# A change to a kernel

A Trainium2 kernel in raw Bass. Each change is traced through the code before it is run; then its result is given, and at the end why.

## The inputs

From the reference program:

~~~python
kernel_name = 'mk_metaformer_d1_conv_nchw256_r2_0886f8'
~~~

The reference program's inputs, by name, type and shape:

~~~text
x: float32 [16, 128, 32, 32]
L0_conv_w_qkv: float32 [768, 128]
L0_conv_w_out: float32 [128, 256]
L0_conv_b_out: float32 [128]
L0_ffn_Wr: float32 [128, 8]
L0_ffn_br: float32 [8]
L0_ffn_W1: float32 [8, 128, 128]
L0_ffn_b1: float32 [8, 128]
L0_ffn_g1: float32 [8, 128]
L0_ffn_be1: float32 [8, 128]
L0_ffn_m1: float32 [8, 128]
L0_ffn_v1: float32 [8, 128]
L0_ffn_W2: float32 [8, 128, 128]
L0_ffn_b2: float32 [8, 128]
L0_ffn_g2: float32 [8, 128]
L0_ffn_be2: float32 [8, 128]
L0_ffn_m2: float32 [8, 128]
L0_ffn_v2: float32 [8, 128]
L0_ffn_Wo: float32 [8, 128, 128]
L0_ffn_bo: float32 [8, 128]
~~~

## The kernel

This version passes the check below. Parts that the changes do not touch are left out, as marked.

~~~python
from contextlib import ExitStack
import numpy as np
import concourse.bass as bass
from concourse import mybir
F32 = mybir.dt.float32
F32R = mybir.dt.float32r
ALU = mybir.AluOpType
ACT = mybir.ActivationFunctionType
AX = mybir.AxisListType
IMAGES, C, SIDE = 16, 128, 32
PIXELS = SIDE * SIDE
CHUNKS = PIXELS // 128
HEADS, HEAD_DIM = 8, 32
LATENT = HEADS * HEAD_DIM
EXPERTS, HIDDEN = 8, 128
BANK = 512
LN_C_EPS, LN_T_EPS, BN_EPS = 1e-6, 1e-5, 1e-3
G1, V1, B1, M1, BE1, G2, V2, B2, M2, BE2 = range(10)
S1, T1, S2 = range(3)
MINUS_HALF, BN_EPS_K, ONE_C, MINUS_ONE = range(4)
CONSTANTS = {MINUS_HALF: -0.5, BN_EPS_K: BN_EPS, ONE_C: 1.0 / C, MINUS_ONE: -1.0}
TWO_MEAN, DIFFERENCE, SQUARES, BETWEEN, MINUS_MEAN, WITHIN, VARIANCE, RSTD, SHIFT = range(9)
def wait(engine, semaphore, count):
    if not isinstance(count, int) or count > 0:
        engine.wait_ge(semaphore, count)
def at(t, n):
    return isinstance(t, int) and t == n
def metaformer_kernel(nc, x, w_qkv, w_out, b_out, Wr, br, W1, W2, Wo, small, bo, ident_in, heads_in, out):
    SLOTS = IMAGES * EXPERTS
    L3_LAG = 4
    RING = 4
    SPREAD = 2
    BRIDGED = 4
    x1_dram = nc.dram_tensor("x1_scratch", [IMAGES, C, PIXELS], F32, kind="Internal").ap()
    xn2_dram = nc.dram_tensor("xn2_scratch", [IMAGES, C, PIXELS], F32, kind="Internal").ap()
    route_dram = nc.dram_tensor("route_scratch", [EXPERTS, PIXELS], F32, kind="Internal").ap()
    with ExitStack() as ctx:
        def sb(name, shape, dt=F32):
            return ctx.enter_context(nc.sbuf_tensor(name, shape, dt))
        def sem(name):
            return ctx.enter_context(nc.semaphore(name))
        psum = ctx.enter_context(nc.psum_tensor("psum", [128, 8, BANK], F32))
        def banks(first, n):
            return psum[:, first:first + n, :].rearrange("p b n -> p (b n)")
        w_hi = sb("w_hi", [128, 3, EXPERTS, 128], F32R)
# ... lines 46 to 56 left out
        def as_tokens(n):
            return route_all[:, n].rearrange("p (n c) -> p n c", n=CHUNKS)
# ... lines 59 to 90 left out
        mT_hi = sb("mT_hi", [C, C], F32R)
        mT_lo = sb("mT_lo", [C, C], F32R)
        xn2T = sb("xn2T", [128, CHUNKS, C])
        xn2 = [sb(f"xn2_{p}", [C, PIXELS]) for p in range(2)]
        st = [sb(f"st{k}", [128, CHUNKS, 6]) for k in range(2)]
        ln = [sb(f"ln{k}", [128, 9, CHUNKS]) for k in range(2)]
        p_tok, p_chan, p_k, p_e, p_g = banks(0, 2), banks(2, 2), banks(4, 2), banks(6, 1), banks(7, 1)
# ... lines 98 to 101 left out
        in_loaded = [sem(f"in_loaded{p}") for p in range(2)]
        res_loaded = [sem(f"res_loaded{p}") for p in range(2)]
        x1_stored = [sem(f"x1_stored{p}") for p in range(2)]
        xn2_stored = [sem(f"xn2_stored{p}") for p in range(2)]
        const_set = sem("const_set")
        wT_done, wk_hi_done, wT_moved = sem("wT_done"), sem("wk_hi_done"), sem("wT_moved")
        bn_step, cols_done, bcast_done, scaled = sem("bn_step"), sem("cols_done"), sem("bcast_done"), sem("scaled")
        shift_done, w1_shifted, w_hi_done, w_split = sem("shift_done"), sem("w1_shifted"), sem("w_hi_done"), sem("w_split")
        k_done, ctx_done, tx_done, y_done = sem("k_done"), sem("ctx_done"), sem("tx_done"), sem("y_done")
        m_done, mx_done, e_done, g_done = sem("m_done"), sem("mx_done"), sem("e_done"), sem("g_done")
        xnt_done, x1t_done, xn2t_done = sem("xnt_done"), sem("x1t_done"), sem("xn2t_done")
        xn2_moved, exp_done, m_hi_done = sem("xn2_moved"), sem("exp_done"), sem("m_hi_done")
        e_moved, xn_hi_done = sem("e_moved"), sem("xn_hi_done")
        copy1_done, copy2_done = sem("copy1_done"), sem("copy2_done")
        g_moved, max_done, negmax_done, ctx_moved = sem("g_moved"), sem("max_done"), sem("negmax_done"), sem("ctx_moved")
        rsum_done, y_moved, stats1_done, m_lo_done = sem("rsum_done"), sem("y_moved"), sem("stats1_done"), sem("m_lo_done")
        x1_done, xn_lo_done, stats2_done, norm2_first = sem("x1_done"), sem("xn_lo_done"), sem("stats2_done"), sem("norm2_first")
# ... lines 119 to 124 left out
        ln_done = [sem(f"ln_done{k}") for k in range(2)]
        norm1_done, norm2_last, feat_done = sem("norm1_done"), sem("norm2_last"), sem("feat_done")
        def rounds(engine, step):
            def valid(t):
                return dict(s=t + 2 < IMAGES, a=0 <= t + 1 < IMAGES, b=0 <= t < IMAGES, c=0 <= t - 1 < IMAGES,
                            f=0 <= t - 2 < IMAGES, d=0 <= t - 3 < IMAGES)
            for t in range(-2, 5):
                step(t, t % 2, **valid(t))
            with engine.Fori(0, (IMAGES - 8) // 2) as i:
                for t in (5, 6):
                    step(2 * i + t, t % 2, s=True, a=True, b=True, c=True, f=True, d=True)
            for t in range(IMAGES - 3, IMAGES):
                step(t, t % 2, **valid(t))
        def x1_tokens(image):
            return xT if at(image, IMAGES - 1) else x1T
        def norm1_split(image):
            return 5 if at(image, 0) else 0
        def norm2_split(image):
            return 5 if isinstance(image, int) and image >= IMAGES - 3 else 3
        def last_round(step, t):
            step(t, t % 2, s=False, a=False, b=False, c=t == IMAGES, f=t <= IMAGES + 1, d=True)
# ... lines 146 to 155 left out
        xs_in = [sb(f"xs_in{p}", [C, PIXELS]) for p in range(2)]
# ... lines 157 to 166 left out
        xs_loaded = [sem(f"xs_loaded{p}") for p in range(2)]
# ... lines 168 to 171 left out
        turned, feat_moved, logits_done, step_done = sem("turned"), sem("feat_moved"), sem("logits_done"), sem("step_done")
# ... lines 173 to 181 left out
        def slots(engine, slot):
            period = 2 * EXPERTS
            first = L3_LAG + EXPERTS
            for s in range(BRIDGED, first):
                slot(s, s, s // EXPERTS)
            trips = (SLOTS - first) // period
            with engine.Fori(0, trips) as i:
                for k in range(first, first + period):
                    slot(period * i + k, k % period, 2 * i + k // EXPERTS)
            for s in range(first + trips * period, SLOTS + L3_LAG):
                slot(s, s % period, s // EXPERTS)
        def exists(s):
            return not isinstance(s, int) or 0 <= s < SLOTS
        block = ctx.enter_context(nc.Block())
        @block.sync
        def _(sp):
# ... lines 198 to 207 left out
            sp.dma_start(br_sb[:], br).then_inc(expert_w, 16)
            for k, w in enumerate((W1, W2, Wo)):
                sp.dma_start(w_raw[:, k], w.rearrange("e c h -> c e h")).then_inc(expert_w, 16)
            def step(t, p, s, a, b, c, f, d):
                q = 1 - p
                if not isinstance(t, int) or -1 <= t < IMAGES - 3:
                    sp.wait_ge(tx_done, t + 2)
                    sp.dma_start(x_in[q], x[t + 3]).then_inc(in_loaded[q], 16)
                if at(t, IMAGES - 2):
                    for r in range(2):
                        sp.wait_ge(xn2_stored[r], 16)
                        sp.dma_start(xs_in[r][:], xn2_dram[r]).then_inc(xs_loaded[r], 16)
                if b:
                    if not isinstance(t, int) or t >= 2:
                        sp.wait_ge(x1t_done, t - 1)
                        sp.wait_ge(x1_stored[p], 8 * t - 8 * p)
                    sp.dma_start(x_res[p][:], x[t]).then_inc(res_loaded[p], 16)
                if d:
                    sp.wait_ge(xn2_moved, t - 2)
                    sp.dma_start(xn2_dram[t - 3], xn2[q][:]).then_inc(xn2_stored[q], 16)
                if c:
                    sp.wait_ge(x1_done, t)
                    sp.dma_start(x1_dram[t - 1], x_res[q][:]).then_inc(x1_stored[q], 16)
            rounds(sp, step)
            for t in range(IMAGES, IMAGES + 3):
# ... lines 233 to 236 left out
            for e in range(SPREAD, EXPERTS):
                sp.dma_start(route_all[:, e, :], route_dram[e:e + 1, :].to_broadcast([128, PIXELS])).then_inc(route_loaded[e], 16)
            for p in range(2):
                sp.wait_ge(x1_stored[p], 16 * (IMAGES // 2))
                sp.wait_ge(xn2_stored[p], 16 * (IMAGES // 2))
                sp.wait_ge(x1t_done, IMAGES)
                sp.dma_start(x_res[p][:], x1_dram[p]).then_inc(x1_loaded[p], 16)
            def load(b, p):
                sp.wait_ge(xs_lo_done, b - 1)
                sp.wait_ge(xs_hi_done, b - 1)
                sp.dma_start(xs_in[p][:], xn2_dram[b]).then_inc(xs_loaded[p], 16)
                sp.wait_ge(out_done, b - 1)
                sp.dma_start(out[b - 2], x_res[p][:]).then_inc(out_stored[p], 16)
                sp.wait_ge(out_stored[p], 8 * b - 8 * p)
                sp.dma_start(x_res[p][:], x1_dram[b]).then_inc(x1_loaded[p], 16)
            with sp.Fori(0, IMAGES // 2 - 1) as i:
                for p in range(2):
# ... lines 254 to 264 left out
        def _(pe):
            pe.wait_ge(ident_loaded, 16)
            def step(t, p, s, a, b, c, f, d):
# ... lines 268 to 282 left out
                    else:
                        pe.wait_ge(copy2_done, t - 2)
                    turn(p_tok, lambda n: x_res[p][:, 128 * n:128 * (n + 1)]).then_inc(x1t_done, 1)
                if d:
                    pe.wait_ge(norm2_first, t - 2)
                    pe.wait_ge(norm2_last, t - 2)
                    wait(pe, xn2_moved, t - 3)
                    turn(p_chan, lambda n: xn2T[:, n, :]).then_inc(xn2t_done, 1)
                if c:
                    pe.wait_ge(ctx_moved, t)
# ... lines 293 to 297 left out
                if at(t, IMAGES):
                    pe.wait_ge(exp_done, 2 * IMAGES)
                    layer1(0, 0, 0)
                if c:
# ... lines 302 to 323 left out
                    mm.then_inc(wT_done, 1)
                if c:
                    pe.wait_ge(m_lo_done, t)
                    wait(pe, xn2_moved, t - 2)
                    for n in range(2):
                        px = slice(BANK * n, BANK * (n + 1))
                        pe.matmul(p_chan[:, px], mT_hi[:], xn_hi[q][:, px], start=True, stop=False)
# ... lines 331 to 353 left out
            def spread_scales(dst, col):
                for e in range(EXPERTS):
                    mm = pe.transpose(dst[:, 128 * e:128 * (e + 1)], cols[:, col, e:e + 1].to_broadcast([128, 128]), ident[:])
                mm.then_inc(bcast_done, 1)
            def shift_weights():
                pe.wait_ge(scaled, 2)
                for e in range(EXPERTS):
                    pe.matmul(p_late[:, 128 * e:128 * (e + 1)], minus_mean[:], w_raw[:, 0, e, :], start=True, stop=False)
                    mm = pe.matmul(p_late[:, 128 * e:128 * (e + 1)], cols[:, T1, e:e + 1].to_broadcast([128, 128]), ident[:],
                                   start=False, stop=True)
                mm.then_inc(shift_done, 1)
            def shifts_through_wo():
                pe.wait_ge(t2_ready, 1)
                for e in range(EXPERTS):
                    mm = pe.matmul(p_g[0:EXPERTS, 256:384], t2_diag[:].rearrange("p e f -> p (e f)")[:, 8 * e:8 * (e + 1)],
                                   w_raw[:, 2, e, :], start=e == 0, stop=e == EXPERTS - 1)
                mm.then_inc(wo_t2_done, 1)
            def turn(dst, chunk):
                return turn_part(dst, 128, chunk)
            def turn_part(dst, rows, chunk):
                for n in range(CHUNKS):
                    mm = pe.transpose(dst[0:rows, 128 * n:128 * (n + 1)], chunk(n), ident[:])
                return mm
            def k_half(t, p, j):
                half = slice(128 * j, 128 * (j + 1))
                if j == 0:
                    pe.wait_ge(xn_lo_done, t + 1)
                wait(pe, exp_done, 2 * t + j)
                for n in range(2):
                    px = slice(BANK * n, BANK * (n + 1))
                    for w, xs in ((wkT_hi, xn_hi), (wkT_lo, xn_hi), (wkT_hi, xn_lo)):
                        mm = pe.matmul(p_k[:, px], w[:, half], xs[p][:, px],
                                       start=w is wkT_hi and xs is xn_hi, stop=xs is xn_lo)
                    mm.then_inc(k_done, 1)
            def turn_e(t, j, h):
                if h == 0:
                    pe.wait_ge(exp_done, 2 * t + j + 1)
                if isinstance(t, int) and t == j == h == 0:
                    pe.wait_ge(w1_shifted, 1)
                wait(pe, e_moved, 4 * t + 2 * j + h)
                for n in range(4):
                    chunk = 4 * h + n
                    mm = pe.transpose(p_e[:, 128 * n:128 * (n + 1)], ek[j][:, 128 * chunk:128 * (chunk + 1)], ident[:])
                mm.then_inc(e_done, 1)
            def add_g(t, p, j, h):
                pe.wait_ge(e_moved, 4 * t + 2 * j + h + 1)
                if isinstance(t, int) and t == j == h == 0:
                    pe.wait_ge(bo_full_done, 1)
                for n in range(4):
                    chunk = 4 * h + n
                    mm = pe.matmul(p_g[:, 128 * j:128 * (j + 1)], xnT[p][:, chunk, :], ekT[j][:, chunk, :],
                                   start=chunk == 0, stop=chunk == CHUNKS - 1)
                if (j, h) == (1, 1):
                    mm.then_inc(g_done, 1)
            def layer(dst, which, e, hi, lo, first, last):
                for w, part in ((w_hi, hi), (w_lo, hi), (w_hi, lo)):
                    for n in range(2):
                        px = slice(BANK * n, BANK * (n + 1))
                        mm = pe.matmul(dst[:, px], w[:, which, e, :], part[:, px],
                                       start=first and w is w_hi and part is hi, stop=last and part is lo, skip_group_check=True)
                return mm
            def layer1(s, k, image):
                e, p = k % EXPERTS, k // EXPERTS
                if e == 0:
                    pe.wait_ge(xs_lo_done, image + 1)
                wait(pe, h1_lo_done, s - 1)
                layer(z1[k % 2], 0, e, xs_hi[p], xs_lo[p], True, True).then_inc(l1_done, 1)
            def layer2(s, k):
                pe.wait_ge(h1_lo_done, s + 1)
                if isinstance(s, int) and s <= 2:
                    wait(pe, z2_moved, s)
                else:
                    pe.wait_ge(h2w_done, s)
                layer(z2, 1, k % EXPERTS, h1_hi[k % 2], h1_lo[k % 2], True, True).then_inc(l2_done, 1)
# ... lines 428 to 448 left out
            layer2(0, 0)
            layer1(2, 2, 0)
            pe.wait_ge(feat_done, IMAGES - 1)
            pe.wait_ge(xn2_moved, IMAGES - 1)
            turn(p_chan, lambda n: feat[:, n, :]).then_inc(turned, 1)
            pe.wait_ge(feat_most_moved, 1)
            last_round(step, IMAGES + 2)
            layer2(1, 1)
            pe.wait_ge(h1_lo_done, 3)
            pe.wait_ge(feat_moved, 1)
            for n in range(CHUNKS):
                mm = pe.matmul(z1[0][:, EXPERTS * n:EXPERTS * (n + 1)], featT[:, 128 * n:128 * (n + 1)], wr_sb[:], start=True, stop=True)
            mm.then_inc(logits_done, 1)
            layer1(3, 3, 0)
            pe.wait_ge(xn2_moved, IMAGES)
            pe.wait_ge(route_done, 1)
            turn_part(y, EXPERTS, lambda n: route[:, n, :]).then_inc(routeT_done, 1)
            turn(z1[0], lambda n: route[:, n, 0:1].to_broadcast([128, 128])).then_inc(spread, 1)
            layer2(2, 2)
            pe.wait_ge(routeT_moved, 1)
            turn(y, lambda n: route[:, n, 1:2].to_broadcast([128, 128])).then_inc(spread, 1)
            pe.wait_ge(spread_moved[1], 1)
            for n in range(2):
                mm = pe.matmul(y[:, BANK * n:BANK * (n + 1)], bo_full[:], routeT[:, BANK * n:BANK * (n + 1)], start=True, stop=True)
            mm.then_inc(bias_done, 1)
            pe.wait_ge(spread_moved[0], 1)
            def slot(s, k, image):
                if exists(s):
                    layer1(s, k, image)
                if exists(s - 1):
                    layer2(s - 1, k - 1)
                if exists(s - L3_LAG):
                    layer3(s, k, image)
            slots(pe, slot)
        @block.scalar
        def _(act):
            def expert_weights_high(k):
                nc.scalar.copy(w_hi[:, k].rearrange("p e h -> p (e h)"),
                               w_raw[:, k].rearrange("p e h -> p (e h)")).then_inc(w_hi_done, 1)
            def step(t, p, s, a, b, c, f, d):
                q = 1 - p
                if at(t, -1):
                    act.wait_ge(expert_w, 6 * 16)
                    expert_weights_high(2)
                if at(t, 0):
                    act.wait_ge(scaled, 2)
                    expert_weights_high(1)
                if c:
                    act.wait_ge(g_done, t)
                    wait(act, ctx_done, t - 1)
                    nc.scalar.copy(gT[:], p_g[:, 0:LATENT]).then_inc(g_moved, 1)
                if b:
                    exp_half(t, p, 0)
                if at(t, 0):
                    act.wait_ge(w1_shifted, 1)
                    expert_weights_high(0)
                if f:
                    act.wait_ge(x1t_done, t - 1)
                    if x1_tokens(t - 2) is x1T:
                        wait(act, norm2_first, t - 2)
                        wait(act, norm2_last, t - 2)
                    else:
                        act.wait_ge(norm1_done, IMAGES)
                    nc.scalar.copy(x1_tokens(t - 2)[:], p_tok).then_inc(copy2_done, 1)
                if d:
                    act.wait_ge(xn2t_done, t - 2)
                    if not isinstance(t, int) or t >= 5:
                        act.wait_ge(xn2_stored[q], 8 * t - 24 - 8 * q)
                    nc.scalar.activation(xn2[q][:], p_chan, ACT.Copy, bias=1.0).then_inc(xn2_moved, 1)
                if c:
                    act.wait_ge(m_done, t)
                    wait(act, mx_done, t - 1)
                    nc.scalar.copy(mT_hi[:], p_g[:, 256:384]).then_inc(m_hi_done, 1)
                if b:
                    move_e(t, 0, 0)
                    exp_half(t, p, 1)
                if s:
                    act.wait_ge(tx_done, t + 3)
                    wait(act, norm1_done, t + 2)
                    if at(t, -1):
                        act.wait_ge(norm1_first, 1)
                    nc.scalar.copy(xT[:], p_tok).then_inc(copy1_done, 1)
                if at(t, -2):
                    act.wait_ge(wT_done, 1)
                    nc.scalar.copy(wkT_hi[:], p_chan[:, 0:LATENT]).then_inc(wk_hi_done, 1)
                if at(t, IMAGES - 1):
                    act.wait_ge(xs_loaded[0], 16)
                    nc.scalar.copy(xs_hi[0][:], xs_in[0][:]).then_inc(xs_hi_done, 1)
                if b:
                    move_e(t, 0, 1)
                    move_e(t, 1, 0)
                if a:
                    act.wait_ge(xnt_done, t + 2)
                    wait(act, mx_done, t)
                    nc.scalar.copy(xn_hi[q][:], p_chan).then_inc(xn_hi_done, 1)
                if b:
                    move_e(t, 1, 1)
            def move_e(t, j, h):
                act.wait_ge(e_done, 4 * t + 2 * j + h + 1)
                wait(act, g_done, t)
                nc.scalar.copy(ekT[j][:, 4 * h:4 * h + 4, :].rearrange("p n d -> p (n d)"), p_e).then_inc(e_moved, 1)
            def exp_half(t, p, j):
                act.wait_ge(negmax_done, 2 * t + j + 1)
                wait(act, e_done, 4 * t + 2 * j - 2)
                if j == 0:
                    wait(act, rsum_done, t - 1)
                nc.scalar.activation(ek[j], p_k, ACT.Exp, bias=negmax[:, j:j + 1],
                                     accum_out=sums[p][:, j:j + 1]).then_inc(exp_done, 1)
            def h1_high(s, k):
                r = k % 2
                act.wait_ge(l1_done, s + 1)
                wait(act, l2_done, s - 1)
                nc.scalar.activation(h1_hi[r][:], z1[r], ACT.Relu).then_inc(h1_hi_done, 1)
            def z2_out(s):
                act.wait_ge(l2_done, s + 1)
                nc.scalar.copy(z2_early[s][:], z2).then_inc(z2_moved, 1)
            def h2_high(s, k):
                r = k % RING
                act.wait_ge(h2w_done, s + 1)
                wait(act, l3_done, s - RING + 1)
                nc.scalar.copy(h2_hi[r][:], h2w[r]).then_inc(h2_hi_done, 1)
# ... lines 570 to 575 left out
            act.wait_ge(turned, 1)
            nc.scalar.mul(feat_most[:], p_chan, 1.0 / IMAGES).then_inc(feat_most_moved, 1)
            h1_high(2, 2)
            act.wait_ge(feat_moved, 1)
            last_round(step, IMAGES + 2)
            z2_out(1)
            act.wait_ge(step_done, 3)
# ... lines 583 to 594 left out
            def slot(s, k, image):
                if exists(s):
                    h1_high(s, k)
                if exists(s - 2):
                    h2_high(s - 2, k - 2)
                if k % EXPERTS == 4 and exists(s + EXPERTS):
                    p = 1 - k // EXPERTS
                    act.wait_ge(xs_loaded[p], 8 * image + (16 if p else 24))
                    wait(act, l1_done, s - 4)
                    nc.scalar.copy(xs_hi[p][:], xs_in[p][:]).then_inc(xs_hi_done, 1)
            slots(act, slot)
        @block.vector
        def _(dve):
            flat = [w_raw[:, k].rearrange("p e h -> p (e h)") for k in range(3)]
            def low_part(k, count):
                dve.wait_ge(w_hi_done, count)
                nc.vector.tensor_tensor(w_lo[:, k].rearrange("p e h -> p (e h)"), flat[k],
                                        w_hi[:, k].rearrange("p e h -> p (e h)").bitcast(F32), ALU.subtract).then_inc(w_split, 1)
            def step(t, p, s, a, b, c, f, d):
                q = 1 - p
                if at(t, -1):
                    dve.wait_ge(ln_done[0], 1)
                    for n in range(norm1_split(0)):
                        ins = nc.vector.tensor_scalar(xnT[0][:, n, :], xT[:, n, :], ln[0][:, RSTD, n:n + 1],
# ... lines 619 to 621 left out
                    for k, scales in enumerate((p_k, p_late)):
                        dve.wait_ge(bcast_done, k + 1)
                        nc.vector.tensor_tensor(flat[k], flat[k], scales, ALU.mult).then_inc(scaled, 1)
                if d:
                    dve.wait_ge(ln_done[1], t - 2)
                    wait(dve, xn2t_done, t - 3)
                    wait(dve, feat_done, t - 3)
                    for n in range(norm2_split(t - 3)):
                        ins = nc.vector.tensor_scalar(xn2T[:, n, :], x1_tokens(t - 3)[:, n, :], ln[1][:, RSTD, n:n + 1],
                                                      ln[1][:, SHIFT, n:n + 1], ALU.mult, ALU.add)
                    ins.then_inc(norm2_first, 1)
                if at(t, IMAGES + 1):
                    h1_low(0, 0)
                if b:
                    head_max(t, 0)
                if at(t, 0):
# ... lines 638 to 640 left out
                    dve.wait_ge(scaled, 1)
                    nc.vector.tensor_tensor(flat[0], flat[0], p_late, ALU.add).then_inc(w1_shifted, 1)
                if c:
                    dve.wait_ge(ctx_done, t)
# ... lines 645 to 670 left out
                if c:
                    dve.wait_ge(mx_done, t)
                    dve.wait_ge(res_loaded[q], 8 * t + (0 if q else 8))
                    nc.vector.scalar_tensor_tensor(out=x_res[q][:], in0=p_chan, scalar=bout_sb[:, 0:1], in1=x_res[q][:],
                                                   op0=ALU.add, op1=ALU.add).then_inc(x1_done, 1)
                if f and b:
                    statistics(1, t - 2, LN_T_EPS)
                if s and b:
                    halves(0, xT, t + 2)
                if a:
                    dve.wait_ge(xn_hi_done, t + 2)
                    nc.vector.tensor_tensor(xn_lo[q][:], p_chan, xn_hi[q][:].bitcast(F32), ALU.subtract).then_inc(xn_lo_done, 1)
                if s and not b:
                    halves(0, xT, t + 2)
                if s:
                    statistics(0, t + 2, LN_C_EPS)
                if at(t, 0):
                    low_part(0, 3)
                if at(t, -2):
                    dve.wait_ge(wk_hi_done, 1)
                    nc.vector.tensor_tensor(wkT_lo[:], p_chan[:, 0:LATENT], wkT_hi[:].bitcast(F32), ALU.subtract)
                    nc.vector.tensor_copy(wvT[:], p_chan[:, LATENT:2 * LATENT])
                    nc.vector.tensor_copy(woutT[:].rearrange("p j c -> p (j c)"), p_chan[:, BANK:BANK + LATENT]).then_inc(wT_moved, 1)
            def halves(k, tokens, image):
                dve.wait_ge((copy1_done, copy2_done)[k], image + 1)
                for n in range(CHUNKS):
                    ins = nc.vector.bn_stats(st[k][:, n, :], tokens[:, n, :])
                ins.then_inc(stats_done[k], 1)
            def statistics(k, image, eps):
                h, o = st[k], ln[k]
                dve.wait_ge(stats_done[k], image + 1)
                wait(dve, ln_done[k], image)
                nc.vector.tensor_tensor(o[:, TWO_MEAN], h[:, :, 1], h[:, :, 4], ALU.add)
                nc.vector.tensor_tensor(o[:, DIFFERENCE], h[:, :, 1], h[:, :, 4], ALU.subtract)
                nc.vector.tensor_tensor(o[:, SQUARES], h[:, :, 2], h[:, :, 5], ALU.add).then_inc(sums_done[k], 1)
                dve.wait_ge(sums_done[k], image + 1)
                nc.vector.scalar_tensor_tensor(out=o[:, BETWEEN], in0=o[:, DIFFERENCE], scalar=0.25, in1=o[:, DIFFERENCE],
                                               op0=ALU.mult, op1=ALU.mult)
                nc.vector.tensor_scalar(o[:, MINUS_MEAN], o[:, TWO_MEAN], -0.5, None, ALU.mult)
                nc.vector.tensor_scalar(o[:, WITHIN], o[:, SQUARES], 1.0 / C, eps, ALU.mult, ALU.add).then_inc(terms_done[k], 1)
                dve.wait_ge(terms_done[k], image + 1)
                nc.vector.tensor_tensor(o[:, VARIANCE], o[:, WITHIN], o[:, BETWEEN], ALU.add).then_inc(var_done[k], 1)
            def head_max(t, j):
                for n in range(2):
                    dve.wait_ge(k_done, 4 * t + 2 * j + n + 1)
                    nc.vector.tensor_reduce(rawmax[:, j, n:n + 1], p_k[:, BANK * n:BANK * (n + 1)], AX.X, ALU.max).then_inc(max_done, 1)
                dve.wait_ge(max_done, 4 * t + 2 * j + 2)
                wait(dve, exp_done, 2 * t + j - 1)
                nc.vector.tensor_scalar(negmax[:, j:j + 1], rawmax[:, j, 0:1], rawmax[:, j, 1:2], -1.0,
                                        ALU.max, ALU.mult).then_inc(negmax_done, 1)
            def h1_low(s, k):
                r = k % 2
                dve.wait_ge(h1_hi_done, s + 1)
                nc.vector.scalar_tensor_tensor(out=h1_lo[r][:], in0=z1[r], scalar=0.0, in1=h1_hi[r][:].bitcast(F32),
                                               op0=ALU.max, op1=ALU.subtract).then_inc(h1_lo_done, 1)
            def weigh(s, k):
                e = k % EXPERTS
                z = z2
                if isinstance(s, int) and s < 2:
                    dve.wait_ge(z2_moved, s + 1)
                    z = z2_early[s][:]
                else:
                    dve.wait_ge(l2_done, s + 1)
                if isinstance(s, int) and s < EXPERTS:
                    dve.wait_ge(*((spread_moved[s], 1) if s < SPREAD else (route_loaded[s], 16)))
                wait(dve, h2_hi_done, s - RING + 1)
                wait(dve, h2_lo_done, s - RING + 1)
                nc.vector.scalar_tensor_tensor(out=h2w[k % RING], in0=z, scalar=minus_t2[:, e:e + 1], in1=route_all[:, e, :],
                                               op0=ALU.max, op1=ALU.mult).then_inc(h2w_done, 1)
            def finish(b, p):
                dve.wait_ge(l3_done, EXPERTS * (b + 1))
                dve.wait_ge(x1_biased, b + 1)
                nc.vector.tensor_tensor(x_res[p][:], y, x_res[p][:], ALU.add).then_inc(out_done, 1)
            rounds(dve, step)
            last_round(step, IMAGES)
            last_round(step, IMAGES + 1)
            h1_low(1, 1)
            last_round(step, IMAGES + 2)
            h1_low(2, 2)
            dve.wait_ge(xn2t_done, IMAGES)
            dve.wait_ge(feat_most_moved, 1)
            nc.vector.scalar_tensor_tensor(out=featT, in0=p_chan, scalar=1.0 / IMAGES, in1=feat_most[:],
                                           op0=ALU.mult, op1=ALU.add).then_inc(feat_moved, 1)
            dve.wait_ge(logits_done, 1)
            nc.vector.tensor_tensor(logits[:], z1[0][:, 0:CHUNKS * EXPERTS].rearrange("p (n e) -> p n e", e=EXPERTS),
                                    br_sb[:].unsqueeze(1).to_broadcast([128, CHUNKS, EXPERTS]), ALU.add).then_inc(step_done, 1)
            dve.wait_ge(step_done, 1)
            nc.vector.tensor_reduce(top[:], logits[:], AX.X, ALU.max).then_inc(step_done, 1)
# ... lines 759 to 761 left out
            dve.wait_ge(grown_done, 1)
            nc.vector.tensor_reduce(total[:], grown[:], AX.X, ALU.add).then_inc(step_done, 1)
            dve.wait_ge(step_done, 4)
            nc.vector.reciprocal(share[:], total[:]).then_inc(step_done, 1)
            dve.wait_ge(step_done, 5)
            nc.vector.tensor_tensor(route[:], grown[:], share[:].unsqueeze(2).to_broadcast([128, CHUNKS, EXPERTS]),
                                    ALU.mult).then_inc(route_done, 1)
            h1_low(3, 3)
            weigh(0, 0)
            weigh(1, 1)
            weigh(2, 2)
            def slot(s, k, image):
                if k % EXPERTS == L3_LAG and exists(s - EXPERTS):
                    finish(image - 1, 1 - k // EXPERTS)
                if exists(s):
                    h1_low(s, k)
                if exists(s - 1):
                    weigh(s - 1, k - 1)
            slots(dve, slot)
            dve.wait_ge(x1_biased, IMAGES)
            for n in range(2):
                dve.wait_ge(l3_done, SLOTS + n)
                px = slice(BANK * n, BANK * (n + 1))
                nc.vector.tensor_tensor(x_res[1][:, px], y[:, px], x_res[1][:, px], ALU.add).then_inc(last_done, 1)
        @block.gpsimd
        def _(pool):
# ... lines 788 to 790 left out
            for k, value in CONSTANTS.items():
                nc.gpsimd.memset(const[:, k], value).then_inc(const_set, 1)
            pool.wait_ge(const_set, 3 + len(CONSTANTS))
            steps = [0]
            def bn(ins):
                steps[0] += 1
                ins.then_inc(bn_step, 1)
                pool.wait_ge(bn_step, steps[0])
            pool.wait_ge(small_loaded, 16)
            for k, (g, v, b, m, be, s) in enumerate(((G1, V1, B1, M1, BE1, S1), (G2, V2, B2, M2, BE2, S2))):
# ... lines 801 to 808 left out
                else:
                    nc.gpsimd.tensor_tensor(t2[:], bn_tmp[:, k], small_sb[:, be], ALU.add).then_inc(cols_done, 1)
            pool.wait_ge(cols_done, 1)
            nc.gpsimd.tensor_tensor(minus_t2[:], t2[:], const[:, MINUS_ONE], ALU.mult)
            nc.gpsimd.tensor_copy(t2_diag[:, :, 0], t2[:]).then_inc(t2_ready, 1)
            def statistics(k, image):
                o = ln[k]
                pool.wait_ge(var_done[k], image + 1)
                nc.gpsimd.tensor_tensor(o[:, RSTD], o[:, VARIANCE], const[:, MINUS_HALF], ALU.pow).then_inc(rstd_done[k], 1)
                pool.wait_ge(rstd_done[k], image + 1)
                nc.gpsimd.tensor_tensor(o[:, SHIFT], o[:, MINUS_MEAN], o[:, RSTD], ALU.mult).then_inc(ln_done[k], 1)
            def norm(k, dst, src, chunks, done):
                nc.gpsimd.tensor_tensor(ln_wait[:], const[:, ONE_C], const[:, ONE_C], ALU.add)
                for n in chunks:
                    ins = nc.gpsimd.tensor_scalar(dst[:, n, :], src[:, n, :], ln[k][:, RSTD, n:n + 1], ln[k][:, SHIFT, n:n + 1],
                                                  ALU.mult, ALU.add)
                ins.then_inc(done, 1)
            def split_low(b, p):
                pool.wait_ge(xs_hi_done, b + 1)
                nc.gpsimd.tensor_tensor(xs_lo[p][:], xs_in[p][:], xs_hi[p][:].bitcast(F32), ALU.subtract).then_inc(xs_lo_done, 1)
            def h2_low(s, k):
                r = k % RING
                pool.wait_ge(h2_hi_done, s + 1)
                nc.gpsimd.tensor_tensor(h2_lo[r][:], h2w[r], h2_hi[r][:].bitcast(F32), ALU.subtract).then_inc(h2_lo_done, 1)
            def step(t, p, s, a, b, c, f, d):
                q = 1 - p
                if a:
                    pool.wait_ge(ln_done[0], t + 2)
                    wait(pool, g_done, t)
                    norm(0, xnT[q], xT, range(norm1_split(t + 1), CHUNKS), norm1_done)
                if d and (not isinstance(t, int) or t < IMAGES + 2):
                    pool.wait_ge(norm2_first, t - 2)
                    pool.wait_ge(norm2_last, t - 2)
                    wait(pool, feat_done, t - 3)
                    nc.gpsimd.tensor_tensor(feat[:], feat[:], xn2T[:], ALU.add).then_inc(feat_done, 1)
                if at(t, IMAGES - 1):
                    split_low(0, 0)
                if f:
                    statistics(1, t - 2)
                    pool.wait_ge(ln_done[1], t - 1)
                    wait(pool, xn2t_done, t - 2)
                    wait(pool, feat_done, t - 2)
                    norm(1, xn2T, x1_tokens(t - 2), range(norm2_split(t - 2), CHUNKS), norm2_last)
                if s:
                    wait(pool, norm1_done, t + 2)
                    statistics(0, t + 2)
            rounds(pool, step)
            def bias_x1(b, p):
                pool.wait_ge(x1_loaded[p], 8 * b + (8 if p else 16))
                nc.gpsimd.tensor_tensor(x_res[p][:], x_res[p][:], bias_out, ALU.add).then_inc(x1_biased, 1)
            for t in range(IMAGES, IMAGES + 3):
                last_round(step, t)
            h2_low(0, 0)
            h2_low(1, 1)
            pool.wait_ge(bias_moved, 1)
            bias_x1(0, 0)
            def slot(s, k, image):
                if exists(s - 2):
                    h2_low(s - 2, k - 2)
                if k % EXPERTS == 5 and exists(s + EXPERTS):
                    split_low(image + 1, 1 - k // EXPERTS)
                if k % EXPERTS == 1 and exists(s):
                    bias_x1(image, k // EXPERTS)
            slots(pool, slot)
def kernel(x, L0_conv_w_qkv, L0_conv_w_out, L0_conv_b_out, L0_ffn_Wr, L0_ffn_br, L0_ffn_W1, L0_ffn_b1, L0_ffn_g1,
# ... lines 874 to 897 left out
    args = [nc.dram_tensor(name, a.shape, F32, kind="ExternalInput").ap() for name, a in arrays.items()]
    out = nc.dram_tensor("out_0", [IMAGES, C, PIXELS], F32, kind="ExternalOutput").ap()
# ... lines 900 to 903 left out
~~~

## The check

Each version is built for the chip and then run in the instruction-level simulator with its race detector on. The run must end, and the outputs must be finite and agree with the reference within bounds. A version can fail by a data race, a semaphore race, a deadlock, NaN or inf, wrong values, a read of memory that it has not written, or a refusal by the build. The simulator fills memory that was never written with NaN and refuses most reads of bytes that still belong to an earlier tile. The race detector takes semaphore waits and drains, with what follows from them, as order. Queue order serves between TensorE's matmuls and transposes, except in the row-tile case below; on another engine it does not order a compute instruction's write after an earlier compute instruction's read, whatever the distance. It also counts as data races, when nothing orders them, two engines on one PSUM bank and 32-partition quadrant, reads included; two matmuls from different row tiles of one tiling mode into one bank and quadrant; and two Pool instructions in which different Q7 cores both read or both write the same 16 partitions, the cores being counted from each operand's start partition. A wait on an engine's compute instruction covers its earlier compute instructions. Most reads of SBUF or PSUM bytes last written under another tensor's name are refused, padding included.

## Change 1, to the kernel above

~~~diff
--- before.py
+++ after.py
@@ -32,7 +32,7 @@
     SPREAD = 2
     BRIDGED = 4
     x1_dram = nc.dram_tensor("x1_scratch", [IMAGES, C, PIXELS], F32, kind="Internal").ap()
-    xn2_dram = nc.dram_tensor("xn2_scratch", [IMAGES, C, PIXELS], F32, kind="Internal").ap()
+    rows_dram = nc.dram_tensor("rows_scratch", [IMAGES, 2, PIXELS], F32, kind="Internal").ap()
     route_dram = nc.dram_tensor("route_scratch", [EXPERTS, PIXELS], F32, kind="Internal").ap()
     with ExitStack() as ctx:
         def sb(name, shape, dt=F32):
@@ -91,7 +91,7 @@
         mT_hi = sb("mT_hi", [C, C], F32R)
         mT_lo = sb("mT_lo", [C, C], F32R)
         xn2T = sb("xn2T", [128, CHUNKS, C])
-        xn2 = [sb(f"xn2_{p}", [C, PIXELS]) for p in range(2)]
+        rows = [sb(f"row_{name}", [C, PIXELS]) for name in ("rstd", "shift")]
         st = [sb(f"st{k}", [128, CHUNKS, 6]) for k in range(2)]
         ln = [sb(f"ln{k}", [128, 9, CHUNKS]) for k in range(2)]
         p_tok, p_chan, p_k, p_e, p_g = banks(0, 2), banks(2, 2), banks(4, 2), banks(6, 1), banks(7, 1)
@@ -102,7 +102,8 @@
         in_loaded = [sem(f"in_loaded{p}") for p in range(2)]
         res_loaded = [sem(f"res_loaded{p}") for p in range(2)]
         x1_stored = [sem(f"x1_stored{p}") for p in range(2)]
-        xn2_stored = [sem(f"xn2_stored{p}") for p in range(2)]
+        rows_stored, rows_loaded = sem("rows_stored"), sem("rows_loaded")
+        xs_scaled, xs_made = sem("xs_scaled"), sem("xs_made")
         const_set = sem("const_set")
         wT_done, wk_hi_done, wT_moved = sem("wT_done"), sem("wk_hi_done"), sem("wT_moved")
         bn_step, cols_done, bcast_done, scaled = sem("bn_step"), sem("cols_done"), sem("bcast_done"), sem("scaled")
@@ -110,7 +111,7 @@
         k_done, ctx_done, tx_done, y_done = sem("k_done"), sem("ctx_done"), sem("tx_done"), sem("y_done")
         m_done, mx_done, e_done, g_done = sem("m_done"), sem("mx_done"), sem("e_done"), sem("g_done")
         xnt_done, x1t_done, xn2t_done = sem("xnt_done"), sem("x1t_done"), sem("xn2t_done")
-        xn2_moved, exp_done, m_hi_done = sem("xn2_moved"), sem("exp_done"), sem("m_hi_done")
+        exp_done, m_hi_done = sem("exp_done"), sem("m_hi_done")
         e_moved, xn_hi_done = sem("e_moved"), sem("xn_hi_done")
         copy1_done, copy2_done = sem("copy1_done"), sem("copy2_done")
         g_moved, max_done, negmax_done, ctx_moved = sem("g_moved"), sem("max_done"), sem("negmax_done"), sem("ctx_moved")
@@ -208,23 +209,33 @@
             sp.dma_start(br_sb[:], br).then_inc(expert_w, 16)
             for k, w in enumerate((W1, W2, Wo)):
                 sp.dma_start(w_raw[:, k], w.rearrange("e c h -> c e h")).then_inc(expert_w, 16)
+            def load_rows(b):
+                for k in range(2):
+                    sp.dma_start(rows[k][:], rows_dram[b, k:k + 1, :].to_broadcast([128, PIXELS])).then_inc(rows_loaded, 16)
             def step(t, p, s, a, b, c, f, d):
                 q = 1 - p
+                if d:
+                    sp.wait_ge(ln_done[1], t - 2)
+                    sp.dma_start(rows_dram[t - 3].rearrange("s (n p) -> p s n", p=128),
+                                 ln[1][:, RSTD:SHIFT + 1, :],
+                                 allow_slow_non_contiguous=True).then_inc(rows_stored, 16)
                 if not isinstance(t, int) or -1 <= t < IMAGES - 3:
                     sp.wait_ge(tx_done, t + 2)
                     sp.dma_start(x_in[q], x[t + 3]).then_inc(in_loaded[q], 16)
-                if at(t, IMAGES - 2):
+                if at(t, IMAGES - 3):
+                    sp.wait_ge(rows_stored, 32)
+                    load_rows(0)
                     for r in range(2):
-                        sp.wait_ge(xn2_stored[r], 16)
-                        sp.dma_start(xs_in[r][:], xn2_dram[r]).then_inc(xs_loaded[r], 16)
+                        sp.wait_ge(x1_stored[r], 16)
+                        sp.dma_start(xs_in[r][:], x1_dram[r]).then_inc(xs_loaded[r], 16)
+                if at(t, IMAGES - 1):
+                    sp.wait_ge(xs_made, 1)
+                    load_rows(1)
                 if b:
                     if not isinstance(t, int) or t >= 2:
                         sp.wait_ge(x1t_done, t - 1)
                         sp.wait_ge(x1_stored[p], 8 * t - 8 * p)
                     sp.dma_start(x_res[p][:], x[t]).then_inc(res_loaded[p], 16)
-                if d:
-                    sp.wait_ge(xn2_moved, t - 2)
-                    sp.dma_start(xn2_dram[t - 3], xn2[q][:]).then_inc(xn2_stored[q], 16)
                 if c:
                     sp.wait_ge(x1_done, t)
                     sp.dma_start(x1_dram[t - 1], x_res[q][:]).then_inc(x1_stored[q], 16)
@@ -238,13 +249,15 @@
                 sp.dma_start(route_all[:, e, :], route_dram[e:e + 1, :].to_broadcast([128, PIXELS])).then_inc(route_loaded[e], 16)
             for p in range(2):
                 sp.wait_ge(x1_stored[p], 16 * (IMAGES // 2))
-                sp.wait_ge(xn2_stored[p], 16 * (IMAGES // 2))
+                sp.wait_ge(rows_stored, 16 * IMAGES)
                 sp.wait_ge(x1t_done, IMAGES)
                 sp.dma_start(x_res[p][:], x1_dram[p]).then_inc(x1_loaded[p], 16)
             def load(b, p):
+                sp.wait_ge(xs_made, b)
+                load_rows(b)
                 sp.wait_ge(xs_lo_done, b - 1)
                 sp.wait_ge(xs_hi_done, b - 1)
-                sp.dma_start(xs_in[p][:], xn2_dram[b]).then_inc(xs_loaded[p], 16)
+                sp.dma_start(xs_in[p][:], x1_dram[b]).then_inc(xs_loaded[p], 16)
                 sp.wait_ge(out_done, b - 1)
                 sp.dma_start(out[b - 2], x_res[p][:]).then_inc(out_stored[p], 16)
                 sp.wait_ge(out_stored[p], 8 * b - 8 * p)
@@ -283,10 +296,9 @@
                     else:
                         pe.wait_ge(copy2_done, t - 2)
                     turn(p_tok, lambda n: x_res[p][:, 128 * n:128 * (n + 1)]).then_inc(x1t_done, 1)
-                if d:
-                    pe.wait_ge(norm2_first, t - 2)
-                    pe.wait_ge(norm2_last, t - 2)
-                    wait(pe, xn2_moved, t - 3)
+                if at(t, IMAGES + 2):
+                    pe.wait_ge(norm2_first, IMAGES)
+                    pe.wait_ge(norm2_last, IMAGES)
                     turn(p_chan, lambda n: xn2T[:, n, :]).then_inc(xn2t_done, 1)
                 if c:
                     pe.wait_ge(ctx_moved, t)
@@ -324,7 +336,6 @@
                     mm.then_inc(wT_done, 1)
                 if c:
                     pe.wait_ge(m_lo_done, t)
-                    wait(pe, xn2_moved, t - 2)
                     for n in range(2):
                         px = slice(BANK * n, BANK * (n + 1))
                         pe.matmul(p_chan[:, px], mT_hi[:], xn_hi[q][:, px], start=True, stop=False)
@@ -449,7 +460,6 @@
             layer2(0, 0)
             layer1(2, 2, 0)
             pe.wait_ge(feat_done, IMAGES - 1)
-            pe.wait_ge(xn2_moved, IMAGES - 1)
             turn(p_chan, lambda n: feat[:, n, :]).then_inc(turned, 1)
             pe.wait_ge(feat_most_moved, 1)
             last_round(step, IMAGES + 2)
@@ -460,7 +470,6 @@
                 mm = pe.matmul(z1[0][:, EXPERTS * n:EXPERTS * (n + 1)], featT[:, 128 * n:128 * (n + 1)], wr_sb[:], start=True, stop=True)
             mm.then_inc(logits_done, 1)
             layer1(3, 3, 0)
-            pe.wait_ge(xn2_moved, IMAGES)
             pe.wait_ge(route_done, 1)
             turn_part(y, EXPERTS, lambda n: route[:, n, :]).then_inc(routeT_done, 1)
             turn(z1[0], lambda n: route[:, n, 0:1].to_broadcast([128, 128])).then_inc(spread, 1)
@@ -510,11 +519,6 @@
                     else:
                         act.wait_ge(norm1_done, IMAGES)
                     nc.scalar.copy(x1_tokens(t - 2)[:], p_tok).then_inc(copy2_done, 1)
-                if d:
-                    act.wait_ge(xn2t_done, t - 2)
-                    if not isinstance(t, int) or t >= 5:
-                        act.wait_ge(xn2_stored[q], 8 * t - 24 - 8 * q)
-                    nc.scalar.activation(xn2[q][:], p_chan, ACT.Copy, bias=1.0).then_inc(xn2_moved, 1)
                 if c:
                     act.wait_ge(m_done, t)
                     wait(act, mx_done, t - 1)
@@ -532,7 +536,7 @@
                     act.wait_ge(wT_done, 1)
                     nc.scalar.copy(wkT_hi[:], p_chan[:, 0:LATENT]).then_inc(wk_hi_done, 1)
                 if at(t, IMAGES - 1):
-                    act.wait_ge(xs_loaded[0], 16)
+                    act.wait_ge(xs_made, 1)
                     nc.scalar.copy(xs_hi[0][:], xs_in[0][:]).then_inc(xs_hi_done, 1)
                 if b:
                     move_e(t, 0, 1)
@@ -576,7 +580,6 @@
             act.wait_ge(turned, 1)
             nc.scalar.mul(feat_most[:], p_chan, 1.0 / IMAGES).then_inc(feat_most_moved, 1)
             h1_high(2, 2)
-            act.wait_ge(feat_moved, 1)
             last_round(step, IMAGES + 2)
             z2_out(1)
             act.wait_ge(step_done, 3)
@@ -599,7 +602,7 @@
                     h2_high(s - 2, k - 2)
                 if k % EXPERTS == 4 and exists(s + EXPERTS):
                     p = 1 - k // EXPERTS
-                    act.wait_ge(xs_loaded[p], 8 * image + (16 if p else 24))
+                    act.wait_ge(xs_made, image + 2)
                     wait(act, l1_done, s - 4)
                     nc.scalar.copy(xs_hi[p][:], xs_in[p][:]).then_inc(xs_hi_done, 1)
             slots(act, slot)
@@ -624,7 +627,6 @@
                         nc.vector.tensor_tensor(flat[k], flat[k], scales, ALU.mult).then_inc(scaled, 1)
                 if d:
                     dve.wait_ge(ln_done[1], t - 2)
-                    wait(dve, xn2t_done, t - 3)
                     wait(dve, feat_done, t - 3)
                     for n in range(norm2_split(t - 3)):
                         ins = nc.vector.tensor_scalar(xn2T[:, n, :], x1_tokens(t - 3)[:, n, :], ln[1][:, RSTD, n:n + 1],
@@ -686,6 +688,9 @@
                     statistics(0, t + 2, LN_C_EPS)
                 if at(t, 0):
                     low_part(0, 3)
+                if at(t, IMAGES - 2):
+                    scale_xs(0, 0)
+                    shift_xs(0, 0)
                 if at(t, -2):
                     dve.wait_ge(wk_hi_done, 1)
                     nc.vector.tensor_tensor(wkT_lo[:], p_chan[:, 0:LATENT], wkT_hi[:].bitcast(F32), ALU.subtract)
@@ -737,6 +742,14 @@
                 wait(dve, h2_lo_done, s - RING + 1)
                 nc.vector.scalar_tensor_tensor(out=h2w[k % RING], in0=z, scalar=minus_t2[:, e:e + 1], in1=route_all[:, e, :],
                                                op0=ALU.max, op1=ALU.mult).then_inc(h2w_done, 1)
+            def scale_xs(b, p):
+                dve.wait_ge(xs_loaded[p], 8 * b + (8 if p else 16))
+                dve.wait_ge(rows_loaded, 32 * b + 32)
+                nc.vector.tensor_tensor(xs_in[p][:], xs_in[p][:], rows[0][:], ALU.mult).then_inc(xs_scaled, 1)
+            def shift_xs(b, p):
+                dve.wait_ge(xs_scaled, b + 1)
+                nc.vector.scalar_tensor_tensor(out=xs_in[p][:], in0=xs_in[p][:], scalar=1.0, in1=rows[1][:],
+                                               op0=ALU.add, op1=ALU.add).then_inc(xs_made, 1)
             def finish(b, p):
                 dve.wait_ge(l3_done, EXPERTS * (b + 1))
                 dve.wait_ge(x1_biased, b + 1)
@@ -747,10 +760,11 @@
             h1_low(1, 1)
             last_round(step, IMAGES + 2)
             h1_low(2, 2)
-            dve.wait_ge(xn2t_done, IMAGES)
+            dve.wait_ge(xn2t_done, 1)
             dve.wait_ge(feat_most_moved, 1)
             nc.vector.scalar_tensor_tensor(out=featT, in0=p_chan, scalar=1.0 / IMAGES, in1=feat_most[:],
                                            op0=ALU.mult, op1=ALU.add).then_inc(feat_moved, 1)
+            scale_xs(1, 1)
             dve.wait_ge(logits_done, 1)
             nc.vector.tensor_tensor(logits[:], z1[0][:, 0:CHUNKS * EXPERTS].rearrange("p (n e) -> p n e", e=EXPERTS),
                                     br_sb[:].unsqueeze(1).to_broadcast([128, CHUNKS, EXPERTS]), ALU.add).then_inc(step_done, 1)
@@ -767,6 +781,7 @@
             nc.vector.tensor_tensor(route[:], grown[:], share[:].unsqueeze(2).to_broadcast([128, CHUNKS, EXPERTS]),
                                     ALU.mult).then_inc(route_done, 1)
             h1_low(3, 3)
+            shift_xs(1, 1)
             weigh(0, 0)
             weigh(1, 1)
             weigh(2, 2)
@@ -777,6 +792,10 @@
                     h1_low(s, k)
                 if exists(s - 1):
                     weigh(s - 1, k - 1)
+                if k % EXPERTS == 2 and exists(s + EXPERTS):
+                    scale_xs(image + 1, 1 - k // EXPERTS)
+                if k % EXPERTS == 3 and exists(s + EXPERTS):
+                    shift_xs(image + 1, 1 - k // EXPERTS)
             slots(dve, slot)
             dve.wait_ge(x1_biased, IMAGES)
             for n in range(2):
@@ -814,6 +833,8 @@
             def statistics(k, image):
                 o = ln[k]
                 pool.wait_ge(var_done[k], image + 1)
+                if k == 1:
+                    wait(pool, rows_stored, 16 * image)
                 nc.gpsimd.tensor_tensor(o[:, RSTD], o[:, VARIANCE], const[:, MINUS_HALF], ALU.pow).then_inc(rstd_done[k], 1)
                 pool.wait_ge(rstd_done[k], image + 1)
                 nc.gpsimd.tensor_tensor(o[:, SHIFT], o[:, MINUS_MEAN], o[:, RSTD], ALU.mult).then_inc(ln_done[k], 1)
@@ -846,7 +867,6 @@
                 if f:
                     statistics(1, t - 2)
                     pool.wait_ge(ln_done[1], t - 1)
-                    wait(pool, xn2t_done, t - 2)
                     wait(pool, feat_done, t - 2)
                     norm(1, xn2T, x1_tokens(t - 2), range(norm2_split(t - 2), CHUNKS), norm2_last)
                 if s:
~~~

### Trace

1. Hunks in order.
 - DRAM: `xn2_dram` becomes `rows_dram` [16, 2, 1024].
 - SBUF: `xn2` (two [128, 1024] F32) becomes `rows` (two of the same size).
 - Semaphores: `xn2_stored` and `xn2_moved` go. `rows_stored`, `rows_loaded`, `xs_scaled` and `xs_made` arrive.
 - SP: `load_rows`; a store of `ln[1][:, RSTD:SHIFT+1, :]` at the head of each `d` step; first `xs_in` loads from `x1_dram` at t=13; `load_rows(1)` at t=15; `load` reads `x1_dram`.
 - PE: the per-image turn of `xn2T` into `p_chan` is left only at t=18; four `xn2_moved` waits go.
 - ACT: the `xn2` move is gone, a `feat_moved` wait is gone, and `xs_hi` copies wait on `xs_made`.
 - DVE: `scale_xs` and `shift_xs` at t=14, in the bridge and in `slots`; one `xn2t_done` wait gone, one now 1.
 - Pool: `statistics(1, ..)` waits `rows_stored`; one `xn2t_done` wait gone.

2. The row store. The source is rows 7 and 8 of `ln[1]`, [128, 2, 8]. The destination is `rows_dram[t - 3].rearrange("s (n p) -> p s n", p=128)`, also [128, 2, 8]. Partition comes from dim 0 on the SBUF side. The largest non-unit outer dims are 128, so 2048 four-byte elements fall 128 to an engine, far below the 65,535 descriptors the Trainium skill (DMA: Bandwidth & Descriptors) allows. Pixel 128n+p gets chunk n, partition p, which matches `turn`.

3. Can Pool overwrite RSTD while the store reads it? `statistics(1, image)` now has `wait(pool, rows_stored, 16 * image)` before the `ALU.pow`. For image 5 it needs 80, which is stores 0 to 4. Store 5 waits `ln_done[1]` at 6, so only one store is ever in flight and the count is unambiguous. Cycle test: the store of image 4 is issued by SP at t=7 after `ln_done[1]` ≥ 5, which Pool gives in round 6; Pool round 7 then waits 80. No cycle, and the DVE scratch rows 0 to 6 are disjoint.

4. First row loads, SP t=13. `rows_stored` ≥ 32 covers rows 0 and 1, because `ln_done[1]` ≥ 11 already implies ten full stores. `x1_stored[r]` ≥ 16 was passed by 96 at t=12 and by the t=13 wait for the other parity. `rows_loaded` reaches 32; `load_rows(1)` comes after `xs_made` ≥ 1, giving 64. The next pair needs `xs_made` ≥ 2. Since each pair is issued only after the previous count was consumed, `32 * b + 32` can be met only by the right DMAs.

5. Does DVE t=14 have its inputs? `scale_xs(0, 0)`: `xs_loaded[0]` ≥ 8·0+16 = 16, `rows_loaded` ≥ 32; both were issued at SP t=13. `shift_xs(0, 0)` waits `xs_scaled` ≥ 1 and rewrites in place, x1·rstd + 1 + shift, the value the old Copy with `bias=1.0` gave. ACT t=15 waits `xs_made` ≥ 1. SP t=15 waits the same, and DVE round 14 needs nothing that SP issues later in the printed lines.

6. `xn2T` without its PE reader. The DVE writes chunks after `feat_done` ≥ t-3, and the Pool `norm` after `feat_done` ≥ t-2, so the `feat` add of the previous image is done. At t=18 PE waits `norm2_first` and `norm2_last` at 16, and nothing writes `xn2T` afterwards. That reader is ordered.

7. `p_chan` after the removals. The mx matmul at c lost `wait(pe, xn2_moved, t - 2)`. That wait guarded the deleted ACT read; at t=1 and 2 the count was ≤ 0, so the other orders there held without it. Parts of PE `step` are left out, so the guard for the `xn_lo` read is only seen in `k_half` (`xn_lo_done` ≥ t+1). The `feat` turn waits `feat_done` ≥ 15, which follows DVE's `norm2_first` of round 17 and so its `x1_done` read in round 16. The t=18 turn follows `feat_most_moved`; the `y` turn follows `feat_moved`. If `y` lies on `p_chan`, both readers are finished.

8. ACT lost `feat_moved` before `last_round`. The wait kept ACT's `p_chan` read off DVE's `featT` read in the same banks. That ACT read no longer exists, and round 18 on ACT is now empty. `z2_out(1)` may move earlier; where `z2_early` lives is left out.

9. Bridge: `scale_xs(1, 1)` needs `xs_loaded[1]` ≥ 8+8 = 16 and `rows_loaded` ≥ 64, both supplied by t=15. `shift_xs(1, 1)` gives `xs_made` = 2. SP `load(2, 0)` waits 2 after the route loads that `weigh(2, 2)` needs, so no cycle.

10. `slots` on DVE, first trips. `first` = 4+8 = 12. The Python part runs s=4..11. At s=10, image 1: `scale_xs(2, 0)` waits `xs_loaded[0]` ≥ 32 and `rows_loaded` ≥ 96, met by loads 0 and 2. At s=11, `shift_xs(2, 0)`. In the loop at i=0, k=18: s=18, image 2, `scale_xs(3, 1)` waits `xs_loaded[1]` ≥ 32. A middle trip, i=3, k=26: s=74, image 9, `scale_xs(10, 0)` waits 96, the six even loads 0..10. All correct.

11. Last trip. `trips` = (128-12)//16 = 7, so i ends at 6 and the loop covers s=12..123. The old guarded sites, k%8 in (4, 5), reach at most k=21, s=117, and s+8=125 exists. The new sites use k%8 in (2, 3), so k reaches 26 and 27. At i=6, k=26: s=122 and s+8=130. Does `exists(s + EXPERTS)` drop it? Its body is `not isinstance(s, int) or 0 <= s < SLOTS`; inside `Fori` s is a register expression, so it returns True when the code is traced. The call is emitted for every trip.

12. What that call waits for: image = 2·6 + 26//8 = 15, so it is `scale_xs(16, 0)`. It does `dve.wait_ge(xs_loaded[0], 8·16+16)` = 144, and `rows_loaded` ≥ 544. The printed SP loads on parity 0 are one at t=13 plus one for each of the 7 trips of `sp.Fori(0, IMAGES // 2 - 1)`: 8·16 = 128. `load_rows` runs for 16 images, 512 in total. The loop's call line is left out, but a load for b=16 would index past `x1_dram`'s 16 images. Neither count is reachable.

13. Consequence: DVE stops at s=122, after `h1_low(122)` and `weigh(121)`. `h1_lo_done` stays at 123, so PE's `layer2` for slot 123 (`h1_lo_done` ≥ 124) never starts, `finish` for image 15 never runs, and the program cannot end.

14. Weighing. The ordering of rows, `xs_in`, `xn2T` and `p_chan` holds where printed. The stop at s=122 is certain on every schedule. The forecast is a hang in the last trip of the slot loop, from a guard that is always true for register-valued slots.

Verdict before the run: it deadlocks (chance of passing: 3 in 100).

### Result

The version deadlocked.

~~~text
DeadlockException: Deadlock detected!
simulate(): machine quiescent with 11 timeline(s) still parked — deadlock:
  The program has branches, so an instruction said to be still to come may never run.
  Core 0: DVE is stuck at I-4721 (FusedRegOps, just before kernel.py:748): xs_loaded0 (Sem169) is 128 and must be >= 144. Everything found on this core that adds to it has run; SP I-262 (DMACopy, kernel.py:260) is the last in program order.
  Core 0: PL is stuck at I-4649 (TensorTensor, kernel.py:853): h2_hi_done (Sem208) is 122 and must be >= 123. ACT I-2935 (TensorCopy, kernel.py:573) would add 1, but comes 1 instruction after I-2934, where ACT is stuck; 5 more instructions would add to it.
  Core 0: SP is stuck at I-308 (DMACopy, kernel.py:269): out_done (Sem214) is 14 and must be >= 15. DVE I-3927 (TensorTensor, kernel.py:756) adds 1 on each pass of its loop, and DVE is stuck in that loop at I-4721; 2 more instructions would add to it.
  Core 0: PE is stuck at I-2168 (EventSemaphore, just before kernel.py:423)
~~~

## Trying a fix

Steps 11 and 12 found this: DVE I-4721 wants `xs_loaded0` at 144, holds 128, for image 16. The two guarded calls need slots whose last loop pass makes image 15; slot 4 of each eight fits, before ACT's `xs_made` wait blocks later slots, excepting `BRIDGED`, already made.

~~~diff
--- before.py
+++ after.py
@@ -793,7 +793,6 @@
                 if exists(s - 1):
                     weigh(s - 1, k - 1)
-                if k % EXPERTS == 2 and exists(s + EXPERTS):
+                if k % EXPERTS == 4 and exists(s + EXPERTS) and not at(s, BRIDGED):
                     scale_xs(image + 1, 1 - k // EXPERTS)
-                if k % EXPERTS == 3 and exists(s + EXPERTS):
                     shift_xs(image + 1, 1 - k // EXPERTS)
             slots(dve, slot)
~~~

The loop now makes images 2i+2 and 2i+3, so it ends at 15; integer slot 124 is dropped. ACT at slot 12 waits `xs_made` 3, supplied by DVE after `h1_low(12)` and `weigh(11)`, neither needing ACT past that wait. SP has those loads issued by then, since `load(b)` needs only earlier images. The remaining risk is a race in left-out lines that the deadlock hid; a pass is likelier. Chance of passing: 80 in 100.

The patched version passed the check.

The run confirms that the loop now ends and the check passes; the patched version was not run on a chip. The patch cures the fault. It gives up the lead of the scaling: both calls move from slots 2 and 3 to slot 4, where ACT copies the same image, and they stand together instead of a slot apart. A shorter `trips` in `slots` is another place to mend.

## Why change 1 failed

The deciding rule comes from the code: `exists` is true for any register-valued slot, so inside the `Fori` a guard on it drops nothing. The sites that were already there, k % 8 of 4 or 5, end at s = 116 and 117, where 124 and 125 still exist; that protected the earlier kernel.

A chip would hang too. The count is unreachable by the code's own arithmetic, and the Trainium skill (Debugging Trainium Hangs) names unsatisfiable semaphore waits as a cause.

The trace in hindsight. Steps 11 and 12 decided it. Step 13 fits the parked PE, but it names the wrong image: `finish` is never called for image 15, whose sum stands after `slots(dve, slot)`. The call that is lost is `finish` for image 14, due at s = 124, and the message agrees, with `out_done` at 14 where SP needs 15.

One detail in step 4 is false. It says `x1_stored[r]` ≥ 16 was passed "by the t=13 wait for the other parity". In `step` that wait stands after the `at(t, IMAGES - 3)` loads. Parity 1 had passed 8·11 - 8 = 80 at t = 11, so the step's conclusion stands. In step 10, "met by loads 0 and 2" holds for `xs_loaded[0]` alone: `rows_loaded` ≥ 96 takes the three row pairs of images 0, 1 and 2, all of which SP issues, so that wait is met too.

Step 12 rested on a left-out call line for the load loop; the message's 128 settles it. Step 7 leaned on left-out PE lines and on an if about `y`; the deadlock says nothing there. The patched version keeps those lines and passed.

To carry over. When a new site inside a hardware-looped body is guarded by a test that is always true for register values, compute its index on the loop's last trip and compare the wait with what the producers can ever supply.
